# A change to a kernel

A Trainium2 kernel in raw Bass. Each change is traced through the code before it is run; then its result is given, and at the end why.

## The inputs

From the reference program:

~~~python
kernel_name = 'mk_adaln_d1_jaxref_r4_25defa'
_drawn_inputs = setup_inputs
def setup_inputs(seed: int=0):
    np.random.seed(seed)
    _w = jnp.asarray
    def _L0_attn_setup():
        import jax, jax.numpy as jnp
        import numpy as np
        B, S, D = (2, 512, 256)
        H = 16
        HD = D // H
        WINDOW = 128
        SCALE = HD ** (-0.5)
        def _local_mask(seq_len):
            idx = jnp.arange(seq_len)
            band = jnp.abs(idx[:, None] - idx[None, :]) <= WINDOW // 2
            return jnp.where(band, 0.0, -jnp.inf).astype(jnp.float32)
        key = jax.random.key(seed)
        ks = jax.random.split(key, 5)
        x = jax.random.normal(ks[0], (B, S, D), dtype=jnp.float32)
        w_qkv = jax.random.normal(ks[1], (D, 3 * D), dtype=jnp.float32) * D ** (-0.5)
        b_qkv = jax.random.normal(ks[2], (3 * D,), dtype=jnp.float32) * 0.02
        w_out = jax.random.normal(ks[3], (D, D), dtype=jnp.float32) * D ** (-0.5)
        b_out = jax.random.normal(ks[4], (D,), dtype=jnp.float32) * 0.02
        return {'x': x, 'w_qkv': w_qkv, 'b_qkv': b_qkv, 'w_out': w_out, 'b_out': b_out}
    _L0_attn_in = _L0_attn_setup()
    def _L0_ffn_setup():
        import jax, jax.numpy as jnp
        import numpy as np
        B, S, H, I = (2, 512, 256, 128)
        E, K, G, TG = (64, 8, 8, 4)
        SCALE = 2.5
        CAP = 256
        key = jax.random.key(seed)
        ks = jax.random.split(key, 6)
        hidden_states = jax.random.normal(ks[0], (B, S, H), jnp.float32)
        gate_w = jax.random.normal(ks[1], (E, H), jnp.float32) * 0.02
        gate_bias = jax.random.normal(ks[2], (E,), jnp.float32) * 0.02
        w_gate = jax.random.normal(ks[3], (E, H, I), jnp.float32) * (1.0 / np.sqrt(H))
        w_up = jax.random.normal(ks[4], (E, H, I), jnp.float32) * (1.0 / np.sqrt(H))
        w_down = jax.random.normal(ks[5], (E, I, H), jnp.float32) * (1.0 / np.sqrt(I))
        return {'hidden_states': hidden_states, 'gate_w': gate_w, 'gate_bias': gate_bias, 'w_gate': w_gate, 'w_up': w_up, 'w_down': w_down}
    _L0_ffn_in = _L0_ffn_setup()
    _L0_c = _w((lambda *s: np.random.randn(*s).astype(np.float32) * 0.05)(8, 256))
    _L0_wmod = _w((lambda *s: np.random.randn(*s).astype(np.float32) * 0.05)(256, 6 * 256) * 256 ** (-0.5))
    _d = {'L0_attn_x': _L0_attn_in['x'], 'L0_attn_w_qkv': _L0_attn_in['w_qkv'], 'L0_attn_b_qkv': _L0_attn_in['b_qkv'], 'L0_attn_w_out': _L0_attn_in['w_out'], 'L0_attn_b_out': _L0_attn_in['b_out'], 'L0_ffn_gate_w': _L0_ffn_in['gate_w'], 'L0_ffn_gate_bias': _L0_ffn_in['gate_bias'], 'L0_ffn_w_gate': _L0_ffn_in['w_gate'], 'L0_ffn_w_up': _L0_ffn_in['w_up'], 'L0_ffn_w_down': _L0_ffn_in['w_down'], 'L0_c': _L0_c, 'L0_wmod': _L0_wmod}
    _x0 = _d['L0_attn_x']
    _d['L0_attn_x'] = jax.random.normal(jax.random.fold_in(jax.random.key(seed), 1), (8, 512, 256), dtype=_x0.dtype)
    del _x0
    return _d
def setup_inputs(seed=0):
    import zlib
    import numpy as np
    out = dict(_drawn_inputs(seed))
    spreads = {}
    factors = {'L0_attn_b_qkv': 4.962, 'L0_attn_b_out': 5.555}
    for name, (base, spread) in spreads.items():
        noise = np.random.default_rng([zlib.crc32(name.encode()), seed]).standard_normal(out[name].shape)
        drawn = base * np.exp(spread * noise) if base else spread * noise
        out[name] = jnp.asarray(drawn.astype(out[name].dtype))
    for name, factor in factors.items():
        out[name] = (out[name] * factor).astype(out[name].dtype)
    return out
~~~

## The kernel

This version passes the check below. Parts that the changes do not touch are left out, as marked.

~~~python
from contextlib import ExitStack
import concourse.bass as bass
from concourse import mybir
F32 = mybir.dt.float32
BF16 = mybir.dt.bfloat16
F16 = mybir.dt.float16
I32 = mybir.dt.int32
I16 = mybir.dt.int16
U32 = mybir.dt.uint32
ALU = mybir.AluOpType
ACT = mybir.ActivationFunctionType
AX_X = mybir.AxisListType.X
P = 128
B, S, D = 8, 512, 256
H, HD, BAND = 16, 16, 64
E, K, G, TG = 64, 8, 8, 4
CAP, I = 256, 128
N = B * S
T = S // P
C = D // P
U = T + 1
KW = S + 2 * BAND
QUADS, HQ = H // 4, 4
SLOTS = QUADS * U
EG = E // G
SCALE = float(HD) ** -0.5
EPS = 1e-5
ROUTE_SCALE = 2.5
HW = D + E + 4
IDCOL = D + E
SLOTROWS = E * CAP
BEHIND = float(1 << 19)
NEG = -1e30
TAKEN = -3e38
PAIRS = [(0, 0), (0, 1), (1, 0), (1, 1), (0, 2), (2, 0)]
MROW = len(PAIRS) * HD
KROWS = MROW + 2
NPT = 4
TURN = (0, 2, 1, 3)
PER = dict(
# ... lines 41 to 46 left out
AT = dict(
# ... lines 48 to 61 left out
BEHIND_IT = dict(
# ... lines 63 to 77 left out
LAST_BUT_ONE = dict(
# ... lines 79 to 93 left out
LAST_BUT_TWO = dict(
# ... lines 95 to 109 left out
SECOND = dict(
# ... lines 111 to 123 left out
def in_turn(bt, n, per):
    if bt.b > 1:
        return divmod(n, per)
    half, r = divmod(n, 2 * per)
    k, j = divmod(r, 2)
    return 2 * half + j, k
def steps(name, now, slot):
    for b, table, where in ((now.b + 1, SECOND if now.b == 0 else AT, slot), (now.b + 2, AT, slot - SLOTS)):
        for k, s in enumerate(table[name] if b < B else ()):
            if s == where:
                yield batch(b), k
def at(name, slot):
    return [k for k, s in enumerate(AT[name]) if s == slot]
def behind(name, now, slot):
    for b, where in ((now.b - 2, slot + SLOTS), (now.b - 1, slot)):
        table = BEHIND_IT if b < B - 3 else LAST_BUT_TWO if b == B - 3 else LAST_BUT_ONE
        for k, s in enumerate(table[name] if b >= 0 else ()):
            if s == where:
                yield batch(b), k
TWO_SENDS = (3, 4, 5, 7, 9, 10, 12, 13, 14, 16, 18, 19)
FIRST_SEND = BEHIND_IT["key"][0] + 1
SENDS = {slot: 1 + (slot % SLOTS in TWO_SENDS) for slot in range(FIRST_SEND, FIRST_SEND + SLOTS)}
assert sum(SENDS.values()) == T * K
SENDS_OF = [SENDS] * B
SENDS_OF[B - 4] = {slot: 2 for slot in range(FIRST_SEND, FIRST_SEND + T * K // 2)}
LATE_SEND = LAST_BUT_TWO["key"][0] + 1
SENDS_OF[B - 3] = {slot: 2 for slot in range(LATE_SEND, LATE_SEND + T * K // 2)}
SENDS_OF[B - 2] = {slot: 2 for slot in range(max(LATE_SEND + T * K // 2 - SLOTS, LAST_BUT_ONE["key"][0] + 1), SLOTS)}
SENDS_OF[B - 1] = {}
def sends(now, slot):
    for b, where in ((now.b - 3, slot + 2 * SLOTS), (now.b - 2, slot + SLOTS), (now.b - 1, slot)):
        if b >= 0 and where in SENDS_OF[b]:
            first = sum(n for s, n in SENDS_OF[b].items() if s < where)
            yield batch(b), range(first, min(first + SENDS_OF[b][where], T * K))
HALVES = (slice(0, T // 2), slice(T // 2, T))
ROUTE_PARTS = [0, 3, 7, 11, 14, 17, 20, 23, 27, 31, 32, 36, 38]
class Batch:
    def __init__(self, b, half, par):
        self.b, self.half, self.par = b, half, par
def batch(b):
    return Batch(b, b // 2, b % 2)
def build(nc, x, w_qkv, b_qkv, w_out, b_out, gate_w, gate_bias, w_gate, w_up, w_down, c, wmod, out):
    with ExitStack() as ctx:
        sems = {name: ctx.enter_context(nc.semaphore("s_" + name)) for name in PER}
        def sem(name):
            return ctx.enter_context(nc.semaphore(name))
        def ps(name, n=512):
            return ctx.enter_context(nc.psum_tensor(name, [P, n], F32))
        def dram(name, shape, dt=F32):
            return nc.dram_tensor(name, shape, dt, kind="Internal").ap()
        def hold(eng, s, v):
            if not isinstance(v, int):
                eng.compute_val(v)
                eng.wait_ge(s_const, NCONST)
            eng.wait_ge(s, v)
        def need(eng, s, v):
            if not isinstance(v, int) or v > 0:
                eng.wait_ge(s, v)
        def after(eng, name, bt, k, apart=False):
            v = bt.b * PER[name] + k
            if isinstance(v, int) and v <= 0:
                return
            if apart or eng is nc.sync or eng is nc.gpsimd:
                hold(eng, sems[name], v)
            else:
                eng.wait_ge(sems[name], v)
        def parts_stored(eng, b, j):
            if b >= 0:
                eng.wait_ge(parts_st[j], 16 * (b + 1))
        def part_made(eng, bt, j, k):
            order = 6 * (j // 2) + 2 * k + j % 2 if bt.b <= 1 else 3 * j + k
            after(eng, "part", bt, order + 1)
        s_par = sem("params_loaded")
        s_cin = sem("c_loaded")
        s_wm1 = sem("wmod_of_first_norm_loaded")
        s_wm2 = sem("rest_of_wmod_loaded")
        s_wq = sem("projection_weights_loaded")
        s_const = sem("constants_made")
        s_pe0 = sem("start_products")
        s_v0 = sem("start_vector_steps")
        s_a0 = sem("start_scalar_steps")
        s_ones = sem("rows_of_ones_loaded")
        s_mod_st = sem("mod_rows_stored")
        s_zero = sem("accumulators_zeroed")
        parts_st = [sem(f"parts_stored{j}") for j in range(4)]
        x_ld = [sem("x_loaded_even"), sem("x_loaded_odd")]
        sent = [sem("rows_sent_even"), sem("rows_sent_odd")]
        s_blank = sem("blank_rows_made")
        s_blank_st = sem("blank_rows_stored")
        s_ix2 = sem("operand_constants")
        s_v1 = sem("gate_steps")
        s_fg = sem("gate_rows_loaded")
        s_bo = sem("out_bias_steps")
        def sbt(stack, name, shape, dt=F32):
            return stack.enter_context(nc.sbuf_tensor(name, shape, dt))
        ident = sbt(ctx, "ident", [P, P])
        ACCROWS = N + CAP
        ZCOLS = ACCROWS * D // B // P // 2
        bS = [ps("scores0"), ps("scores1")]
        bST = [ps("scoresT0"), ps("scoresT1")]
        bO = ps("outT")
        bT = ps("turns")
        bA = ps("stageA")
        bC = ps("stageC")
        parts_d = [dram(f"parts_d{i}", [2, 3, D, S], BF16) for i in range(2)]
        mod_d = dram("mod_d", [B, 5, D])
# ... lines 230 to 236 left out
        before = sb("before", [P, P], BF16)
# ... lines 238 to 270 left out
        MT = sb("MT", [32, P], BF16)
        PT = [sb(f"PT{i}", [P, 2, 2 * P]) for i in range(NPT)]
# ... lines 273 to 314 left out
        NW, NX, NY = 36, 12, 6
        WEIGHTS_BEHIND = 19
# ... lines 317 to 331 left out
        NF = 8
# ... lines 333 to 347 left out
        ACC = [e % 3 if e < 54 else e % 2 for e in range(E)]
        NCONST = 29
        NSET = 4
        BLANKS = 32
        BLANK_AT = {0: [0, 0, 1, 1, 2, 2, 3, 4, 5, 14, 15, 16, 17, 18], 1: [0, 1, 2, 3, 4, 5, 6, 7, 8, 13, 14, 15]}
        BLANKS_FIRST = BLANKS - sum(len(v) for v in BLANK_AT.values())
        FILLS = {3: [0, 1], 4: [2, 3], 0: [4, 5], 1: [6, 7], 2: []}
        LATE = dict(onT=(bA, bST[0]), op=(bST[1], bO), h2T=(bA, bST[0]), lg=(bC, bS[0]), cnt=(bT, bS[1]))
        LATE_ROUTE = PER["route"] - 2 * (T // 2)
        empty_rows = slots_d.rearrange("(h p q e) c -> h q p (e c)", h=2, p=P, e=4)
        def blank_rows(eng, n):
            h, q = divmod(n, BLANKS // 2)
            eng.dma_start(empty_rows[h, q], blank[:, h].rearrange("p e c -> p (e c)")).then_inc(s_blank_st, 16)
        FIRST = (bS[0], bS[1], bST[0], bST[1])
        def sub_no(bt, j, k):
            return (4 * (j // 2) + 2 * k + j % 2 if bt.b <= 1 else 2 * j + k) + 1
        def stage(bt, j):
            return bC if bt.b == 1 and j % 2 else bA
        def load_side(eng, bt, half, which):
            heads = slice(half * H // 2, (half + 1) * H // 2)
            rows = slice(half * P, (half + 1) * P)
            stack, lo = ((Qs, 0), (Ks, BAND))[which]
            for n, pair in enumerate(PAIRS):
                src = parts_d[bt.par][which, pair[which], rows, :].rearrange("(h d) s -> d h s", d=HD)
                eng.dma_start(stack[bt.par][n:MROW:len(PAIRS), heads, lo:lo + S], src
                              ).then_inc(sems[("qk_ld", "qk_ld1")[half]], 16)
        def rows_added(eng, e):
            eng.wait_ge(mo["y_st"][e % NY], 32 * (e // NY + 1))
        block = ctx.enter_context(nc.Block())
        def ahead_of(now, nxt, g, u):
            q = g + 1 + (u >= U - 2)
            return (now, q) if q < QUADS else (nxt, q - QUADS)
        def batches(body):
            for b in range(B):
                body(batch(b - 1) if b > 0 else None, batch(b), batch(b + 1) if b < B - 1 else None)
        @block.sync
        def _(sp):
# ... lines 385 to 389 left out
            sp.dma_start(bqk[:], b_qkv[0:4 * P].rearrange("(c p) -> p c", p=P),
                         allow_slow_non_contiguous=True).then_inc(s_wq, 16)
            sp.dma_start(wm[:, :, 2 * D:6 * D], wmod.rearrange("(c p) n -> p c n", p=P)[:, :, 2 * D:6 * D]
                         ).then_inc(s_wm2, 16)
            sp.dma_start(bvc[:], b_qkv[2 * D:3 * D].rearrange("(c p) -> p c", p=P),
                         allow_slow_non_contiguous=True).then_inc(s_par, 16)
            sp.dma_start(bo[:], bc(b_out, D)).then_inc(s_par, 16)
            sp.dma_start(gb[:], bc(gate_bias, E)).then_inc(s_par, 16)
# ... lines 398 to 406 left out
            def zero_acc(bt):
                i = slice(bt.b, bt.b + 1)
                if bt.b == 0:
                    sp.dma_start(acc_d[0][N:ACCROWS, :].rearrange("(p r) d -> p (r d)", p=P), zero[:, 0:CAP * D // P]
                                 ).then_inc(s_zero, 16)
                for k in range(1, 3):
                    for h in range(2):
                        dst = acc_d[k].rearrange("r d -> (r d)").rearrange("(b h p n) -> b h p n", b=B, h=2, p=P)[i, h]
                        sp.dma_start(dst.rearrange("o p n -> p (o n)"), zero[:]).then_inc(s_zero, 16)
            def load_w(e, n):
                sp.dma_start(wgu[n][:, 0], w_gate[e].rearrange("o (c p) i -> p (o c) i", p=P)).then_inc(mo["w_ld"][n], 16)
                sp.dma_start(wgu[n][:, 1], w_up[e].rearrange("o (c p) i -> p (o c) i", p=P)).then_inc(mo["w_ld"][n], 16)
                sp.dma_start(wd[n][:], w_down[e].rearrange("o i d -> i (o d)")).then_inc(mo["w_ld"][n], 16)
            def load_x(bt):
                after(sp, "xn", bt, 0)
                row = x[bass.ds(bt.b, 1)] if not isinstance(bt.b, int) else x[bt.b:bt.b + 1]
                sp.dma_start(xt[:], row.rearrange("o (t p) d -> p (o t) d", p=P)).then_inc(x_ld[bt.par], 16)
            def load_c(bt):
                after(sp, "h2", bt, 0)
                after(sp, "xs", bt, 0)
                i = bass.ds(bt.b, 1) if not isinstance(bt.b, int) else slice(bt.b, bt.b + 1)
                sp.dma_start(xc[:], x[i].rearrange("o (t p) d -> p (o t) d", p=P)).then_inc(sems["c_ld"], 16)
                sp.dma_start(mr[:], mod_d[i, 0:4, :].rearrange("o k d -> o (k d)").to_broadcast([P, 4 * D])
                             ).then_inc(sems["c_ld"], 16)
            def store_parts(bt, j):
                part_made(sp, bt, j, 2)
                if j == 0:
                    after(sp, "qk_ld", bt, 0)
                    after(sp, "qk_ld1", bt, 0)
                f = TURN[j]
                dst = parts_d[bt.par][f // 2, :, (f % 2) * P:(f % 2 + 1) * P, :]
                sp.dma_start(dst.rearrange("k p s -> p k s"), parts[:, j, :, :]).then_inc(parts_st[j], 16)
            def load_stack(bt, half, sides=range(2)):
                for which in sides:
                    parts_stored(sp, bt.b, 2 * half + which)
                if bt.b == 1:
                    sp.wait_ge(s_pe0, 6)
                if bt.b >= 2:
                    after(sp, "STp", Batch(bt.b - 1, 0, 0), 0)
                for which in sides:
                    load_side(sp, bt, half, which)
            def body(prev, now, nxt):
                for slot in range(SLOTS):
                    g, u = divmod(slot, U)
                    for bt, _ in steps("load_x", now, slot):
                        load_x(bt)
                    if not prev and slot == 13:
                        store_mod()
                    if now.b == 1 and slot == 0:
                        sp.wait_ge(s_mod_st, 48)
                    if slot == 0 and prev:
                        load_c(prev)
                    for bt, j in steps("store", now, slot):
# ... lines 460 to 465 left out
                    for bt, _ in behind("x1_store", now, slot):
                        store_x1(bt)
                    if not nxt and slot >= 1:
                        early_w(now, slot)
            def early_w(now, slot):
                if slot == 1:
                    after(sp, "pv", now, 0)
                    after(sp, "vp", Batch(now.b + 1, 0, 0), 0)
                    for j in range(4):
                        parts_stored(sp, now.b, j)
                after(sp, "exp", now, 2 * slot)
                load_w(slice(slot - 1, slot), slot - 1)
            def store_x1(bt):
                after(sp, "xs", bt, 1)
                sp.dma_start(acc_d[0][bt.b * S:(bt.b + 1) * S, :].rearrange("(t p) d -> p t d", p=P), x1[:]
                             ).then_inc(sems["x1_st"], 16)
            def store_mod():
                sp.wait_ge(s_v0, 10)
                sp.dma_start(mod_d[:, 0:5:4, :], gates[:, 0, :, :]).then_inc(s_mod_st, 16)
                sp.dma_start(mod_d[:, 3, :], sil[:, 2, :]).then_inc(s_mod_st, 16)
                sp.dma_start(mod_d[:, 1:3, :], gates[:, 1, :, :]).then_inc(s_mod_st, 16)
# ... lines 487 to 491 left out
            load_stack(first, 1)
            batches(body)
            last = batch(B - 1)
            load_c(last)
            rows = slots_d.rearrange("(h p e) c -> p h e c", h=2, p=P)
            def load_f2():
                rows_added(sp, max(e for e in range(E) if ACC[e] == 2))
                for b in range(B):
                    sp.dma_start(f2[b][:], acc_d[2][b * S:(b + 1) * S, :].rearrange("(p t) d -> p t d", p=P)
                                 ).then_inc(mo["f2_ld"], 16)
            def load_slots(e):
                if e >= NX:
                    rows_added(sp, e - NX)
                sp.dma_start(xg[e % NX][:], rows[:, :, e, :]).then_inc(mo["x_ld"][e % NX], 16)
            after(sp, "pv", batch(B), 0)
            for n in range(WEIGHTS_BEHIND, NW):
                load_w(slice(n, n + 1), n)
            store_x1(last)
            for i in range(2):
                sp.wait_ge(sent[i], 16 * T * K * B // 2)
            for e in range(NX):
                load_slots(e)
            for e in range(E):
                if NX <= e + 8 < E:
                    load_slots(e + 8)
                if e + NW < E:
                    sp.wait_ge(mo["yp"], e + 1)
                    load_w(slice(e + NW, e + NW + 1), e)
                if e == E - 5:
                    load_f2()
            sp.dma_start(fg[:], mod_d[:, 4, :].unsqueeze(0).to_broadcast([P, B, D])).then_inc(s_fg, 16)
            for e in range(E - NY, E):
                rows_added(sp, e)
            def load_f(i, n):
                for k in range(2):
                    sp.dma_start(fa[n][:, k], acc_d[k][0:N, :].rearrange("(b p t) d -> b p t d", b=B, p=P)[i]
                                 .rearrange("o p t d -> p (o t) d")).then_inc(mo["f_ld"][n], 16)
            def store_f(i, n):
                sp.dma_start(out[i].rearrange("o (p t) d -> p (o t) d", p=P), fa[n][:, 0]).then_inc(mo["f_st"], 16)
# ... lines 531 to 542 left out
        def _(pool):
            gp = nc.gpsimd
            n = [0]
            last_slot = pool.to_reg(SLOTROWS - 1)
            last_acc = pool.to_reg(ACCROWS - 1)
            def const(ins):
                ins.then_inc(s_const, 1)
                n[0] += 1
                pool.wait_ge(s_const, n[0])
            const(gp.memset(half_c[:], -0.5))
            const(gp.memset(ident[:], 0.0))
            const(gp.affine_select(out=ident[:], in_=ident[:], compare_op=ALU.not_equal, fill=1.0, base=0,
                                   pattern=[[-1, P]], channel_multiplier=1))
            const(gp.tensor_copy(identb[:], ident[:]))
            const(gp.tensor_scalar(minus[:, 0, :], ident[:], -1.0 / SCALE, None, ALU.mult))
            const(gp.tensor_scalar(minus[:, 1, :], ident[:], -1.0, None, ALU.mult))
            pool.wait_ge(s_blank, 1)
            gp.iota(blank[:, :, :, IDCOL].bitcast(I32), pattern=[[P, 2], [0, 4]], base=N, channel_multiplier=1).then_inc(s_blank, 1)
            def a_rstd(bt):
                after(pool, "aggr", bt, T)
                after(pool, "xn", bt, 0)
                gp.tensor_scalar(ve[:], mv[:, :, 1], EPS, None, ALU.add).then_inc(sems["rstd"], 1)
                after(pool, "rstd", bt, 1)
                gp.tensor_tensor(rs[:], ve[:], half_c[:], ALU.pow).then_inc(sems["rstd"], 1)
                gp.tensor_scalar(nmean[:], mv[:, :, 0], -1.0, None, ALU.mult).then_inc(sems["rstd"], 1)
                after(pool, "rstd", bt, 3)
                gp.tensor_tensor(nmean[:], nmean[:], rs[:], ALU.mult).then_inc(sems["rstd"], 1)
            def c_rstd(bt, half):
                ts = HALVES[half]
                after(pool, "aggr2", bt, ts.stop)
                after(pool, "xn2", bt, 0)
                gp.tensor_scalar(ve2[:, ts], mv2[:, ts, 1], EPS, None, ALU.add).then_inc(sems["rstd2"], 1)
                after(pool, "rstd2", bt, 4 * half + 1)
                gp.tensor_tensor(rs2[:, ts], ve2[:, ts], half_c[:, ts], ALU.pow).then_inc(sems["rstd2"], 1)
                gp.tensor_scalar(nmean2[:, ts], mv2[:, ts, 0], -1.0, None, ALU.mult).then_inc(sems["rstd2"], 1)
                after(pool, "rstd2", bt, 4 * half + 3)
                gp.tensor_tensor(nmean2[:, ts], nmean2[:, ts], rs2[:, ts], ALU.mult).then_inc(sems["rstd2"], 1)
            def send(bt, i):
                if bt.b == B - 1 and i % (T // 2 * K) == 0:
                    half = i // (T // 2 * K)
                    after(pool, "key", bt, 2 * half + 2)
                    after(pool, "idc", bt, half + 1)
                    after(pool, "route", bt, LATE_ROUTE * (half + 1))
                    after(pool, "h2", bt, 2 * half + 2)
                elif i == 0:
                    pool.wait_ge(s_blank_st, 16 * BLANKS)
                    after(pool, "key", bt, 2)
                    after(pool, "idc", bt, 1)
                    after(pool, "route", bt, PER["route"])
                    after(pool, "h2", bt, 4)
                t, k = divmod(i, K)
                pool.indirect_dma_start(
                    out=slots_d[:, :], in_=H2[bt.par][:, t, :], in_offset=None,
                    out_offset=bass.IndirectOffsetOnAxis(ap=dest[bt.par][:, t, k:k + 1], axis=0),
                    bounds_check=last_slot, oob_is_err=False).then_inc(sent[bt.par], 16)
            def send_some(bt, rows, now, slot):
                for n, i in enumerate(rows):
                    if n == 0:
                        after(pool, "exp", now, 2 * slot)
                    else:
                        after(pool, "pv", now, 2 * slot)
                    send(bt, i)
            def body(prev, now, nxt):
                for slot in range(SLOTS):
                    g, u = divmod(slot, U)
                    for bt, _ in steps("a_rstd", now, slot):
                        a_rstd(bt)
                    for bt, half in behind("c_rstd", now, slot):
                        c_rstd(bt, half)
                    for bt, rows in sends(now, slot):
                        send_some(bt, rows, now, slot)
            a_rstd(batch(0))
            const(gp.memset(onesb[:], 1.0))
# ... lines 616 to 625 left out
            const(gp.iota(enum[:], pattern=[[0, T], [1, E]], base=0, channel_multiplier=0,
                          allow_small_or_imprecise_dtypes=True))
            const(gp.memset(lowerg[:], 1.0))
            const(gp.affine_select(out=lowerg[:], in_=lowerg[:], compare_op=ALU.is_gt, fill=0.0, base=0,
# ... lines 630 to 659 left out
            def scatter(e):
                for h in range(2):
                    pool.indirect_dma_start(
                        out=acc_d[ACC[e]][:, :], in_=ys[e % NY][:, h, :], in_offset=None,
                        out_offset=bass.IndirectOffsetOnAxis(ap=xg[e % NX][:, h, IDCOL:IDCOL + 1].bitcast(U32), axis=0),
                        bounds_check=last_acc, oob_is_err=True, compute_op=ALU.add).then_inc(mo["y_st"][e % NY], 16)
            after(pool, "x1_st", Batch(B, 0, 0), 0)
            pool.wait_ge(s_zero, 16 * (4 * B + 1))
# ... lines 668 to 674 left out
        def _(act):
# ... lines 676 to 678 left out
            def a_norm(bt):
                after(act, "rstd", bt, 4)
                after(act, "hTp", bt, 0)
                for t in range(T):
                    sc_.activation(xn[:, t, :], xt[:, t, :], ACT.Identity, scale=rs[:, t:t + 1], bias=nmean[:, t:t + 1]
                                   ).then_inc(sems["xn"], 1)
            def a_hT(bt, k, bank=bA):
                after(act, "hTp", bt, k + 1)
                after(act, "mcol", bt, 1)
                after(act, "vp", bt, 0)
                sc_.activation(hT[:, k, BAND:BAND + S], bank[:, :], ACT.Identity, scale=mcol[:, 2 + k:3 + k],
                               bias=mcol[:, k:k + 1]).then_inc(sems["hT"], 1)
            def a_part(bt, j, k, bank=bA):
                if k == 0:
                    after(act, "proj", bt, j + 1)
                    parts_stored(act, bt.b - 1, j)
                else:
                    after(act, "sub", bt, sub_no(bt, j, k - 1))
                f = TURN[j]
                sc_.activation(parts[:, j, k, :], bank[:, :], ACT.Identity, scale=SCALE if f < 2 else 1.0,
                               bias=bqk[:, f:f + 1]).then_inc(sems["part"], 1)
            def a_v(bt, j):
                after(act, "vp", bt, j + 1)
                if bt.b >= 2:
                    after(act, "pv", Batch(bt.b - 1, 0, 0), 0)
                us = slice(2 * j, min(2 * j + 2, U))
                nu = us.stop - us.start
                sc_.activation(Va[bt.par][:, us, :, 0:HD], bA[:, 0:nu * D].rearrange("p (u h d) -> p u h d", u=nu, d=HD),
                               ACT.Copy).then_inc(sems["v"], 1)
            def exps(bt, g, u, p):
                m = 10 * g + 2 * u + p
                after(act, "STp", bt, m + 1)
                after(act, "pv", bt, m - NPT + 1)
                w = P if u in (0, U - 1) else 2 * P
                src = bST[m % 2][:, 0:2 * w].rearrange("p (h q) -> p h q", h=2)
                sc_.activation(PT[m % NPT][:, :, 0:w], src, ACT.Exp).then_inc(sems["exp"], 1)
            def take_mT(bt, g):
                after(act, "mTp", bt, g + 1)
                after(act, "mrow_ld", bt, 16 * g)
                sc_.activation(MT[:], bT[0:32, 0:P // 2].bitcast(BF16), ACT.Copy).then_inc(sems["mT"], 1)
                after(act, "mT", bt, g + 1)
                act.dma_start(Qs[bt.par][MROW:KROWS, HQ * g:HQ * g + HQ, :].rearrange("a h q -> a (h q)"),
                              MT[:]).then_inc(sems["mrow_ld"], 16)
            def take_oT(bt, g):
                after(act, "pv", bt, 10 * g + 10)
                after(act, "oTp", bt, g)
                sc_.activation(OTs[:], bO[:, :], ACT.Copy).then_inc(sems["oTs"], 1)
            def c_onT(bt, k, bank=bC):
                after(act, "onTp", bt, k + 1)
                after(act, "op", bt, 0)
                if bt.b == 0:
                    act.wait_ge(s_mod_st, 48)
                sc_.activation(onT[:, k, :], bank[:, :], ACT.Copy).then_inc(sems["onT"], 1)
            def c_xhat(bt, half):
                need(act, sent[bt.par], 16 * T * K * (bt.b // 2))
                after(act, "h2Tp", bt, 0)
                after(act, "rstd2", bt, 4 * half + 4)
                for t in range(T)[HALVES[half]]:
                    sc_.activation(H2[bt.par][:, t, 0:D], x1[:, t, :], ACT.Identity, scale=rs2[:, t:t + 1],
                                   bias=nmean2[:, t:t + 1]).then_inc(sems["xn2"], 1)
            def c_h2T(bt, k, bank=bC):
                after(act, "h2Tp", bt, k + 1)
                after(act, "lg", bt, 0)
                sc_.activation(h2T[:, k, :], bank[:, :], ACT.Copy).then_inc(sems["h2T"], 1)
            def c_ex(bt):
                after(act, "lg", bt, 1)
                after(act, "route", bt, 0)
                sc_.activation(ex[:], bC[:, 0:T * E], ACT.Exp, scale=-1.0).then_inc(sems["ex"], 1)
            store_blank = lambda n: blank_rows(act, n)
            def body(prev, now, nxt):
                for slot in range(SLOTS):
# ... lines 750 to 754 left out
                    exps(now, g, u, 1)
                    if u == 2 and (g < QUADS - 1 or nxt):
                        take_mT(*((now, g + 1) if g < QUADS - 1 else (nxt, 0)))
                    if u == 0 and (g > 0 or prev):
                        take_oT(*((now, g - 1) if g > 0 else (prev, QUADS - 1)))
                    for bt, _ in steps("a_norm", now, slot):
# ... lines 761 to 803 left out
            for h in range(2):
# ... lines 805 to 810 left out
                sc_.activation(ex[:, 2 * h * E:2 * (h + 1) * E], LATE["lg"][h][:, 0:2 * E], ACT.Exp, scale=-1.0
                               ).then_inc(sems["ex"], 1)
            def take_x(e):
                act.wait_ge(mo["xTp"], 2 * e + 1)
                need(act, mo["gp"], e - 1)
                sc_.activation(xgT[e % 2][:, 0, :], bS[e % 2][:, 0:CAP], ACT.Copy).then_inc(mo["xTc"], 1)
            def silu(e):
                act.wait_ge(mo["gp"], e + 1)
                need(act, mo["hm"], e - 1)
                sc_.activation(sg[e % 2][:], bST[e % 2][:, 0:CAP], ACT.Silu).then_inc(mo["sg"], 1)
            def scale_y(e):
                act.wait_ge(mo["yp"], e + 1)
                if e >= NY:
                    rows_added(act, e - NY)
                yb = bO if e % 2 == 0 else bT
                for h in range(2):
                    sc_.activation(ys[e % NY][:, h, :], yb[:, h * D:(h + 1) * D], ACT.Copy,
                                   scale=xg[e % NX][:, h, D + e:D + e + 1]).then_inc(mo["yc"], 1)
            take_x(0)
            for e in range(E):
                silu(e)
                if e < E - 1:
                    take_x(e + 1)
                if e > 0:
                    scale_y(e - 1)
            scale_y(E - 1)
        @block.tensor
        def _(pe):
            mm = nc.tensor.matmul
            pe.wait_ge(s_const, 3)
            pe.wait_ge(s_v0, 3)
            for k in range(C):
                nc.tensor.transpose(bA[:, k * B:(k + 1) * B], sil[:, 2, k * P:(k + 1) * P], ident[0:B, 0:B]
                                    ).then_inc(s_pe0, 1)
            pe.wait_ge(s_v0, 4)
            pe.wait_ge(s_wm1, 16)
            for n in range(4):
                col = (n // 2) * D + (n % 2) * P
                for k in range(C):
                    last = mm(bT[:, n * B:(n + 1) * B], wm[:, k, col:col + P], silT[:, k, :], start=(k == 0), stop=(k == C - 1))
            last.then_inc(s_pe0, 1)
            def turn_gw():
                for k in range(C):
                    last = nc.tensor.transpose(bC[:, k * E:(k + 1) * E], gw[:, k * P:(k + 1) * P], ident[0:E, 0:E])
                last.then_inc(s_pe0, 1)
            def gate_sums():
                pe.wait_ge(s_wm2, 16)
                for n, bank in enumerate(bST):
                    for q, col in enumerate(((2, 5), (3, 4))[n]):
                        for k in range(C):
                            last = mm(bank[0:B, q * D:(q + 1) * D], silT[:, k, :], wm[:, k, col * D:(col + 1) * D],
                                      start=(k == 0), stop=(k == C - 1))
                    last.then_inc(s_pe0, 1)
            def value_bias():
                pe.wait_ge(s_bo, 1)
                for k in range(C):
                    last = mm(bC[:, 0:D], bvw[:, k, :], wo[:, k, :], start=(k == 0), stop=(k == C - 1))
                last.then_inc(s_pe0, 1)
            def a_hT(bt, k, bank=bA):
                after(pe, "xn", bt, T)
                if k == 0:
                    after(pe, "v", bt, 0)
                elif bank is bA:
                    after(pe, "hT", bt, k)
                for t in range(T):
                    last = nc.tensor.transpose(bank[:, t * P:(t + 1) * P], xn[:, t, k * P:(k + 1) * P], ident[:])
                last.then_inc(sems["hTp"], 1)
            def a_proj(bt, j, bank=bA):
# ... lines 879 to 888 left out
                for k in range(C):
                    last = mm(bank[:, :], wqkv[:, k, f * P:(f + 1) * P], hT[:, k, BAND:BAND + S], start=(k == 0), stop=(k == C - 1))
                last.then_inc(sems["proj"], 1)
            def a_sub(bt, j, k, bank=bA):
                part_made(pe, bt, j, k)
                mm(bank[:, :], minus[:, 0 if TURN[j] < 2 else 1, :], parts[:, j, k, :], start=False, stop=(k == 1),
                   skip_group_check=True).then_inc(sems["sub"], 1)
            def a_v(bt, j):
                if j == 0 and bt.b > 0:
                    after(pe, "part", bt, 12)
                elif j > 0:
                    after(pe, "v", bt, j)
                for i, u in enumerate(range(2 * j, min(2 * j + 2, U))):
                    for k in range(C):
                        last = mm(bA[:, i * D:(i + 1) * D], hT[:, k, u * P:(u + 1) * P], wqkv[:, k, 2 * D:3 * D],
                                  start=(k == 0), stop=(k == C - 1))
                last.then_inc(sems["vp"], 1)
            def fills(bt, g, ks):
                if not ks:
                    return
                if g == 0 and ks[0] == 0:
                    after(pe, "qk_ld", bt, 192)
                if g == QUADS // 2 and ks[0] == 0:
# ... lines 912 to 921 left out
            def turn_m(bt, g):
                after(pe, "m2", bt, 2 * g + 2)
                after(pe, "on", bt, g - 1)
                nc.tensor.transpose(bT[:, 0:P // 2].bitcast(BF16), M2[:], identb[:]).then_inc(sems["mTp"], 1)
            def qrange(u):
                return max(u - 1, 0) * P, min(u + 1, T) * P
# ... lines 928 to 957 left out
            def turn_o(bt, g):
                after(pe, "oTs", bt, g + 1)
                after(pe, "mT", *((bt, g + 2) if g < QUADS - 1 else (Batch(bt.b + 1, 0, 0), 1)))
                for t in range(T):
                    last = nc.tensor.transpose(bT[:, t * P:(t + 1) * P], OTs[:, t * P:(t + 1) * P], ident[:])
                last.then_inc(sems["oTp"], 1)
            def turn_o_last(bt):
                after(pe, "oTs", bt, QUADS)
                after(pe, "on", bt, QUADS - 1)
                for t in range(T):
                    last = nc.tensor.transpose(bT[:, t * P:(t + 1) * P], OTs[:, t * P:(t + 1) * P], ident[:])
                last.then_inc(sems["oTp"], 1)
            def c_onT(bt, k, bank=bC):
                after(pe, "on", bt, QUADS)
                if bank is bC and k == 0:
                    after(pe, "key", bt, -1)
                elif bank is bC:
                    after(pe, "onT", bt, k)
                for t in range(T):
                    last = nc.tensor.transpose(bank[:, t * P:(t + 1) * P], on[:, t, k * P:(k + 1) * P], ident[:])
                last.then_inc(sems["onTp"], 1)
# ... lines 979 to 992 left out
            def c_h2T(bt, k, bank=bC):
                after(pe, "h2", bt, 4)
                if bank is bC and k == 0:
                    after(pe, "t1", bt, 2)
                elif bank is bC:
                    after(pe, "h2T", bt, k)
                for t in range(T):
                    last = nc.tensor.transpose(bank[:, t * P:(t + 1) * P], H2[bt.par][:, t, k * P:(k + 1) * P], ident[:])
                last.then_inc(sems["h2Tp"], 1)
            def c_lg(bt):
                after(pe, "h2T", bt, C)
                for t in range(T):
                    for k in range(C):
                        last = mm(bC[:, t * E:(t + 1) * E], h2T[:, k, t * P:(t + 1) * P], gwT[:, k, :],
                                  start=(k == 0), stop=(k == C - 1))
                last.then_inc(sems["lg"], 1)
            def e_cnt(bt, bank=bC):
                after(pe, "ex", bt, 1)
                after(pe, "pre", bt, T + 1)
                mm(bank[:, 0:T * E], before[:], selb[:], start=True, stop=False)
                mm(bank[:, 0:T * E], onesb[0:1, :], enum[:], start=False, stop=False)
                mm(bank[:, 0:T * E], ones64[:], Spre[:, 0:T, :].rearrange("p t e -> p (t e)"), start=False, stop=True
                   ).then_inc(sems["cntp"], 1)
# ... lines 1016 to 1083 left out
            def turn_half(bank, rows):
                for k in range(C):
                    for i in range(2):
                        at = (2 * k + i) * P
                        turned = nc.tensor.transpose(bank[:, at:at + P], rows(i, slice(k * P, (k + 1) * P)), ident[:])
                return turned
            def late_onT(h):
                after(pe, "on", last, QUADS)
                turn_half(LATE["onT"][h], lambda i, d: on[:, 2 * h + i, d]).then_inc(sems["onTp"], 1)
            def late_op(h):
                after(pe, "onT", last, h + 1)
                bank = LATE["op"][h]
                mm(bank[:, :], onesb[0:3, :], bo3[0:3, :, :].rearrange("p i d -> p (i d)"), start=True, stop=False,
                   skip_group_check=True)
                for i in range(2):
                    t = 2 * h + i
                    for k in range(C):
                        prod = mm(bank[:, i * D:(i + 1) * D], onT[:, k, t * P:(t + 1) * P], wo[:, k, :],
                                  start=False, stop=(k == C - 1), skip_group_check=True)
                prod.then_inc(sems["op"], 1)
            def late_h2T(h):
                after(pe, "h2", last, 2 * h + 2)
                turn_half(LATE["h2T"][h], lambda i, d: H2[last.par][:, 2 * h + i, d]).then_inc(sems["h2Tp"], 1)
            def late_lg(h):
                after(pe, "h2T", last, h + 1)
                if h == 0:
                    after(pe, "key", last, -1)
                for i in range(2):
                    t = 2 * h + i
                    for k in range(C):
                        prod = mm(LATE["lg"][h][:, i * E:(i + 1) * E], h2T[:, k, t * P:(t + 1) * P], gwT[:, k, :],
                                  start=(k == 0), stop=(k == C - 1))
                prod.then_inc(sems["lg"], 1)
            def late_cnt(h):
                after(pe, "pre", last, 3 + 2 * h)
                bank, n = LATE["cnt"][h], 2 * E
                mm(bank[:, 0:n], before[:], selb[:, h * n:(h + 1) * n], start=True, stop=False)
                mm(bank[:, 0:n], onesb[0:1, :], enum[:, 0:n], start=False, stop=False)
                mm(bank[:, 0:n], ones64[:], Spre[:, 2 * h:2 * h + 2, :].rearrange("p t e -> p (t e)"), start=False,
                   stop=True).then_inc(sems["cntp"], 1)
            late_onT(0)
            late_onT(1)
# ... lines 1126 to 1130 left out
            for h in range(2):
                late_cnt(h)
            def turn_x(e):
                par = e % 2
                pe.wait_ge(mo["x_ld"][e % NX], 16 * (e // NX + 1))
                if e == 1:
                    after(pe, "key", batch(B - 1), 4)
                need(pe, mo["xTc"], e - 1)
                need(pe, mo["xTd"], e - 1)
                for k, bank in ((0, bS[par]), (1, bA if par == 0 else bC)):
                    for h in range(2):
                        last = nc.tensor.transpose(bank[:, h * P:(h + 1) * P], xg[e % NX][:, h, k * P:(k + 1) * P],
                                                   ident[:])
                    last.then_inc(mo["xTp"], 1)
            def expert(e):
                par = e % 2
                pe.wait_ge(mo["xTc"], e + 1)
                pe.wait_ge(mo["xTd"], e + 1)
                pe.wait_ge(mo["w_ld"][e % NW], 48 * (e // NW + 1))
                need(pe, mo["hm"], e - 1)
                for a in range(2):
                    for k in range(C):
                        last = mm(bST[par][:, a * CAP:(a + 1) * CAP], wgu[e % NW][:, a, k, :], xgT[par][:, k, :],
                                  start=(k == 0), stop=(k == C - 1))
                last.then_inc(mo["gp"], 1)
            def expert_out(e):
                par = e % 2
                pe.wait_ge(mo["hm"], e + 1)
                need(pe, mo["yc"], 2 * e - 2)
                yb = bO if par == 0 else bT
                for h in range(2):
                    last = mm(yb[:, h * D:(h + 1) * D], hm[par][:, h * P:(h + 1) * P], wd[e % NW][:], start=True, stop=True)
                last.then_inc(mo["yp"], 1)
            turn_x(0)
            for e in range(E):
                expert(e)
                if e < E - 1:
                    turn_x(e + 1)
                if e > 0:
                    expert_out(e - 1)
            expert_out(E - 1)
        @block.vector
        def _(dve):
            v = nc.vector
            def a_stats(bt, half):
                ts = range(2 * half, 2 * half + 2)
                if half == 0:
                    dve.wait_ge(x_ld[bt.par], bt.half * 16 + 16)
                for t in ts:
                    v.bn_stats(stats[:, t, :], xt[:, t, :]).then_inc(sems["stats"], 1)
                after(dve, "rstd", bt, 0, apart=True)
                for t in ts:
                    after(dve, "stats", bt, t + 1, apart=True)
                    v.bn_aggr(mv[:, t, :], stats[:, t, :]).then_inc(sems["aggr"], 1)
            def a_mod(bt):
                after(dve, "hT", bt, 0)
                i = bt.b if isinstance(bt.b, int) else None
                src = modT[:, i, :] if i is not None else modT[:, bass.ds(bt.b, 1), :].rearrange("p o n -> p (o n)")
                v.tensor_copy(mcol[:], src).then_inc(sems["mcol"], 1)
            def maxima(bt, g, ks):
                for n in ks:
# ... lines 1192 to 1196 left out
                    for i in range(2):
                        at = 2 * (8 * g + n) + i
                        after(dve, "smax", bt, at - 1, apart=True)
                        h = 2 * pr + i
                        ins = v.tensor_tensor_reduce(out=junk[:, i, :], in0=bS[n % 2][:, i * 2 * P:(i + 1) * 2 * P],
# ... lines 1202 to 1204 left out
            def split_m(bt, g):
                after(dve, "mTp", bt, g)
                after(dve, "smax", bt, 16 * (g + 1))
                flat = mrowmax[:, :, :].rearrange("p h t -> p (h t)")
                v.tensor_scalar(M2[:, 0:16], flat, -1.0, None, ALU.mult).then_inc(sems["m2"], 1)
                after(dve, "m2", bt, 2 * g + 1)
                v.scalar_tensor_tensor(M2[:, 16:32], flat, -1.0, M2[:, 0:16], ALU.mult, ALU.subtract
                                       ).then_inc(sems["m2"], 1)
            def norm_o(bt, g):
                after(dve, "oTp", bt, g + 1)
                if g == 0:
                    after(dve, "onTp", bt, 0)
                after(dve, "on", bt, g)
                src = bT[:, :].rearrange("p (t h d) -> p t h d", t=T, d=32)
                v.reciprocal(rec[:], src[:, :, :, HD]).then_inc(sems["rec"], 1)
                after(dve, "rec", bt, g + 1)
                v.tensor_tensor(on[:, :, g * 64:(g + 1) * 64].rearrange("p t (h d) -> p t h d", d=HD), src[:, :, :, 0:HD],
                                rec[:, :, :].unsqueeze(3).to_broadcast([P, T, HQ, HD]), ALU.mult).then_inc(sems["on"], 1)
            def c_x1(bt, n, bank=bC):
                after(dve, "op", bt, n + 1)
                after(dve, "x1_st", bt, 0)
                after(dve, "stats2", bt, 0)
                after(dve, "c_ld", bt, 32)
                dst = x1[:, 2 * n:2 * n + 2, :]
                v.tensor_tensor(dst, bank[:, :].rearrange("p (t d) -> p t d", t=2),
                                mr[:, 0, :].unsqueeze(1).to_broadcast([P, 2, D]), ALU.mult).then_inc(sems["t1"], 1)
                after(dve, "t1", bt, n + 1)
                v.tensor_tensor(dst, dst, xc[:, 2 * n:2 * n + 2, :], ALU.add).then_inc(sems["x1"], 1)
            def c_stats(bt, half):
                ts = range(2 * half, 2 * half + 2)
                after(dve, "x1", bt, half + 1)
                for t in ts:
                    v.bn_stats(stats2[:, t, :], x1[:, t, :]).then_inc(sems["stats2"], 1)
                after(dve, "rstd2", bt, 0, apart=True)
                for t in ts:
                    after(dve, "stats2", bt, t + 1, apart=True)
                    v.bn_aggr(mv2[:, t, :], stats2[:, t, :]).then_inc(sems["aggr2"], 1)
            def c_norm(bt, half):
                ts = HALVES[half]
                rows = H2[bt.par][:, ts, 0:D]
                after(dve, "xn2", bt, ts.stop)
                for k in range(2):
                    if k == 1:
                        after(dve, "h2", bt, 2 * half + 1)
                    v.tensor_tensor(rows, rows, mr[:, 2 - k, :].unsqueeze(1).to_broadcast([P, T // 2, D]),
                                    (ALU.mult, ALU.add)[k]).then_inc(sems["h2"], 1)
            def c_xs(bt):
                after(dve, "xn2", bt, T)
                v.tensor_tensor(x1[:], x1[:], mr[:, 3, :].unsqueeze(1).to_broadcast([P, T, D]), ALU.mult
                                ).then_inc(sems["xs"], 1)
            def out_bias(part):
# ... lines 1256 to 1269 left out
                else:
                    v.tensor_scalar(bo3[:, 0, :], selb[:], ident[:, 0:1], None, ALU.mult).then_inc(s_bo, 1)
                    dve.wait_ge(s_bo, 7)
                    v.scalar_tensor_tensor(bo3[:, 0, :], bo3[:, 1, :], ident[:, 1:2], bo3[:, 0, :], ALU.mult, ALU.add
# ... lines 1274 to 1285 left out
                def step(op, *args, **kw):
                    after(dve, "route", bt, done[0], apart=op in (v.max, v.match_replace))
                    op(*args, **kw).then_inc(sems["route"], 1)
                    done[0] += 1
# ... lines 1290 to 1360 left out
                def step(op, *args, **kw):
                    after(dve, "route", bt, done[0], apart=op in (v.max, v.match_replace))
                    op(*args, **kw).then_inc(sems["route"], 1)
                    done[0] += 1
# ... lines 1365 to 1370 left out
                def pick(t):
                    tt = tmp[:, t * G:(t + 1) * G, :].rearrange("p g e -> p (g e)")
                    rr = rep[:, t * G:(t + 1) * G, :].rearrange("p g e -> p (g e)")
                    step(v.max, top8[:, t, :], tt)
                    step(v.match_replace, rr, top8[:, t, :], tt, TAKEN)
# ... lines 1376 to 1497 left out
            def setup(ins):
                ins.then_inc(s_ix2, 1)
                nset[0] += 1
# ... lines 1501 to 1536 left out
                c_stats(last, n)
            c_norm(last, 0)
            c_norm(last, 1)
            late_route(last, 0)
            late_key(last, 0)
            late_route(last, 1)
            late_key(last, 1)
            c_xs(last)
            def take_x(e):
                dve.wait_ge(mo["xTp"], 2 * e + 2)
                need(dve, mo["gp"], e - 1)
                bank = bA if e % 2 == 0 else bC
                v.tensor_copy(xgT[e % 2][:, 1, :], bank[:, 0:CAP]).then_inc(mo["xTd"], 1)
            def hidden(e):
                dve.wait_ge(mo["sg"], e + 1)
                need(dve, mo["yp"], e - 1)
                v.tensor_tensor(hm[e % 2][:], bST[e % 2][:, CAP:2 * CAP], sg[e % 2][:], ALU.mult).then_inc(mo["hm"], 1)
            take_x(0)
            for e in range(E):
                if e < E - 1:
                    take_x(e + 1)
                hidden(e)
            dve.wait_ge(s_fg, 16)
            dve.wait_ge(mo["f2_ld"], 16 * B)
            for b in range(B):
                a = fa[b % NF]
                dve.wait_ge(mo["f_ld"][b % NF], 32 * (b // NF + 1))
                v.tensor_tensor(a[:, 0], a[:, 0], a[:, 1], ALU.add).then_inc(mo["fsum"], 1)
                dve.wait_ge(mo["fsum"], 3 * b + 1)
                v.tensor_tensor(a[:, 0], a[:, 0], f2[b][:], ALU.add).then_inc(mo["fsum"], 1)
                dve.wait_ge(mo["fsum"], 3 * b + 2)
                v.tensor_tensor(a[:, 0], a[:, 0], fg[:, b, :].unsqueeze(1).to_broadcast([P, T, D]), ALU.mult
                                ).then_inc(mo["fsum"], 1)
_INS = ["L0_attn_x", "L0_attn_w_qkv", "L0_attn_b_qkv", "L0_attn_w_out", "L0_attn_b_out", "L0_ffn_gate_w",
        "L0_ffn_gate_bias", "L0_ffn_w_gate", "L0_ffn_w_up", "L0_ffn_w_down", "L0_c", "L0_wmod"]
def kernel(**inputs):
    import numpy as np
    import concourse.bacc as bacc
    from concourse.bass_utils import run_bass_kernel_spmd
    nc = bacc.Bacc("TRN2", target_bir_lowering=False, num_devices=1)
    arrays, args = {}, []
    for name in _INS:
        a = np.ascontiguousarray(inputs[name])
        arrays[name + "_dram"] = a
        args.append(nc.dram_tensor(name + "_dram", a.shape, mybir.dt.from_np(a.dtype), kind="ExternalInput").ap())
    out = nc.dram_tensor("out_dram", (B, S, D), F32, kind="ExternalOutput").ap()
# ... lines 1583 to 1586 left out
~~~

## The check

Each version is built for the chip and then run in the instruction-level simulator with its race detector on. The run must end, and the outputs must be finite and agree with the reference within bounds. A version can fail by a data race, a semaphore race, a deadlock, NaN or inf, wrong values, a read of memory that it has not written, or a refusal by the build. The simulator fills memory that was never written with NaN and refuses most reads of bytes that still belong to an earlier tile. The race detector takes semaphore waits and drains, with what follows from them, as order. Queue order serves between TensorE's matmuls and transposes, except in the row-tile case below; on another engine it does not order a compute instruction's write after an earlier compute instruction's read, whatever the distance. It also counts as data races, when nothing orders them, two engines on one PSUM bank and 32-partition quadrant, reads included; two matmuls from different row tiles of one tiling mode into one bank and quadrant; and two Pool instructions in which different Q7 cores both read or both write the same 16 partitions, the cores being counted from each operand's start partition. A wait on an engine's compute instruction covers its earlier compute instructions. Most reads of SBUF or PSUM bytes last written under another tensor's name are refused, padding included.

## Change 1, to the kernel above

~~~diff
--- before.py
+++ after.py
@@ -155,6 +155,7 @@
         if b >= 0 and where in SENDS_OF[b]:
             first = sum(n for s, n in SENDS_OF[b].items() if s < where)
             yield batch(b), range(first, min(first + SENDS_OF[b][where], T * K))
+MOST = 20
 HALVES = (slice(0, T // 2), slice(T // 2, T))
 ROUTE_PARTS = [0, 3, 7, 11, 14, 17, 20, 23, 27, 31, 32, 36, 38]
 class Batch:
@@ -208,6 +209,7 @@
         parts_st = [sem(f"parts_stored{j}") for j in range(4)]
         x_ld = [sem("x_loaded_even"), sem("x_loaded_odd")]
         sent = [sem("rows_sent_even"), sem("rows_sent_odd")]
+        s_most = sem("most_rows_of_last_batch_sent")
         s_blank = sem("blank_rows_made")
         s_blank_st = sem("blank_rows_stored")
         s_ix2 = sem("operand_constants")
@@ -507,8 +509,9 @@
             for n in range(WEIGHTS_BEHIND, NW):
                 load_w(slice(n, n + 1), n)
             store_x1(last)
+            sp.wait_ge(s_most, 16 * MOST)
             for i in range(2):
-                sp.wait_ge(sent[i], 16 * T * K * B // 2)
+                sp.wait_ge(sent[i], 16 * (T * K * B // 2 - (MOST if i == last.par else 0)))
             for e in range(NX):
                 load_slots(e)
             for e in range(E):
@@ -594,7 +597,8 @@
                 pool.indirect_dma_start(
                     out=slots_d[:, :], in_=H2[bt.par][:, t, :], in_offset=None,
                     out_offset=bass.IndirectOffsetOnAxis(ap=dest[bt.par][:, t, k:k + 1], axis=0),
-                    bounds_check=last_slot, oob_is_err=False).then_inc(sent[bt.par], 16)
+                    bounds_check=last_slot, oob_is_err=False
+                    ).then_inc(s_most if bt.b == B - 1 and i < MOST else sent[bt.par], 16)
             def send_some(bt, rows, now, slot):
                 for n, i in enumerate(rows):
                     if n == 0:
@@ -827,11 +831,14 @@
                     sc_.activation(ys[e % NY][:, h, :], yb[:, h * D:(h + 1) * D], ACT.Copy,
                                    scale=xg[e % NX][:, h, D + e:D + e + 1]).then_inc(mo["yc"], 1)
             take_x(0)
-            for e in range(E):
+            silu(0)
+            take_x(1)
+            scale_y(0)
+            for e in range(1, E):
                 silu(e)
                 if e < E - 1:
                     take_x(e + 1)
-                if e > 0:
+                if e > 1:
                     scale_y(e - 1)
             scale_y(E - 1)
         @block.tensor
@@ -1161,12 +1168,20 @@
                 for h in range(2):
                     last = mm(yb[:, h * D:(h + 1) * D], hm[par][:, h * P:(h + 1) * P], wd[e % NW][:], start=True, stop=True)
                 last.then_inc(mo["yp"], 1)
+            def idle_products(n):
+                for i in range(n):
+                    mm(bO[:, 0:P], ident[:], ident[:], start=True, stop=True)
+            pe.wait_ge(s_most, 16 * MOST)
+            idle_products(76)
             turn_x(0)
-            for e in range(E):
+            expert(0)
+            turn_x(1)
+            expert_out(0)
+            for e in range(1, E):
                 expert(e)
                 if e < E - 1:
                     turn_x(e + 1)
-                if e > 0:
+                if e > 1:
                     expert_out(e - 1)
             expert_out(E - 1)
         @block.vector
@@ -1552,7 +1567,9 @@
                 need(dve, mo["yp"], e - 1)
                 v.tensor_tensor(hm[e % 2][:], bST[e % 2][:, CAP:2 * CAP], sg[e % 2][:], ALU.mult).then_inc(mo["hm"], 1)
             take_x(0)
-            for e in range(E):
+            hidden(0)
+            take_x(1)
+            for e in range(1, E):
                 if e < E - 1:
                     take_x(e + 1)
                 hidden(e)
~~~

### Trace

1. The hunks in order.
- Constant `MOST = 20`.
- New semaphore `s_most`.
- SP: before `load_slots`, a wait of `16 * MOST` on `s_most`; the `sent[i]` total drops by MOST for `last.par`.
- Pool: `send` increments `s_most` instead of `sent[bt.par]` for batch 7, i < 20.
- ACT: expert 0 is peeled, `scale_y(0)` moves ahead of `silu(1)`.
- PE: wait on `s_most`, 76 products of `ident` into `bO[:, 0:P]`, and `expert_out(0)` moved ahead of `expert(1)`.
- DVE: `hidden(0)` moves ahead of `take_x(1)`.

2. Counts. T=4, K=8, B=8, so a batch has 32 sends and each parity has 128. `last.par` is 7 % 2 = 1. `sent[1]` now gets batches 1, 3 and 5 in full (96 sends) plus 12 of batch 7, which is 108 x 16 = 1728. The SP wait is 16 * (128 - 20) = 1728. `sent[0]` stays at 2048. `s_most` gets 20 x 16 = 320, and both of its waits are 320. Every one of these waits needs the full total, so no subset of the unordered DMA increments can meet it. The Trainium skill's DMA page warns that two transfers in flight on one semaphore may fill an intermediate count; a wait on the full total is free of that.

3. Does another wait on `sent[1]` see a changed meaning? `c_xhat` for batch 7 waits 16*32*3 = 1536, exactly batches 1, 3 and 5. Batch 7's sends need `h2` of batch 7, which follows that `c_xhat`, so none of them can fill the count early. Moving 20 of them to another semaphore only takes increments away later. late_key, e_key and the Pool's tail are partly left out; any wait there for batch 7's `dest` precedes the sends, and no printed line waits for `sent[1]` beyond 1728.

4. Can PE hang on `s_most`? `SENDS_OF[B - 1] = {}`, so batch 7's sends lie in Pool's tail, whose lines are left out. Send 0 waits for `key` 2, `idc` 1, `LATE_ROUTE` and `h2` 2. Send 16 waits for `key` 4, `idc` 2, 2*`LATE_ROUTE` and `h2` 4. Sends 17 to 19 add no waits. These come from DVE's `c_norm` (`h2`), `late_route` and `late_key`, the last two fed by `late_lg`, ACT's exponentials and `late_cnt(0)` and `late_cnt(1)`. PE issues both counts before its new wait. DVE issues `late_key(last, 1)` before its expert `take_x(0)`. No visible condition of sends 0..19 needs an expert product, so the wait is met.

5. Can SP's extra wait block? SP has issued `store_x1(last)` and the weights by then. `s_most` depends on Pool and DVE only, and the same sends were needed by the old wait. Together the two waits still cover all 256 sends before `slots_d` is read. This closes.

6. `idle_products` writes bank bO. Who reads it last? In the tail `op=(bST[1], bO)`: `late_op(1)` writes bO and DVE's `c_x1` for n = 1 reads it. DVE's printed loop ends with `c_stats(last, n)`, and `c_stats` for half 1 waits for `x1` 2, so it follows that read. `c_norm(last, 0)` comes later and raises `h2`. PE waited for `h2` in `late_h2T`, and `s_most` implies send 16's `h2` 4 besides. ACT's `take_oT` read of bO for the last group precedes `oTs` at QUADS, on which `turn_o_last` waited. The reads are therefore ordered before the first idle product. bT and bS[1] hold the counts, bC and bS[0] the logits; none is bO.

7. Who touches bO next? `expert_out(0)` on PE with `start=True` over columns 0:256 and 256:512. The two writers are TensorE on the same full tile, and the PSUM page says its matmuls complete in program order. The idle products have no reader. With `start=True` in `expert_out(0)`, old data and bits do not enter the result. ACT reads bO only after `yp` 1, incremented by that later product.

8. Operands of the idle product: `ident` is fp32 [128, 128] in SBUF, in both places, and the output is 128 fp32 columns (512 bytes) in one bank. PE waited for `s_const` 3, which covers the `affine_select` that finishes `ident`. No later printed line writes it. Legal and ordered.

9. First trips of the expert loops, looking for a cycle.
- PE: `turn_x(0)` makes xTp 2; ACT and DVE take it, xTc 1 and xTd 1.
- PE: `expert(0)` makes gp 1. `turn_x(1)` needs `key` 4 and its load, making xTp 4.
- ACT: `silu(0)` on gp 1 makes sg 1. DVE: `hidden(0)` on sg 1 makes hm 1.
- PE: `expert_out(0)` waits hm 1 and makes yp 1.
- ACT: `take_x(1)` on xTp 3 makes xTc 2, then `scale_y(0)` on yp 1 makes yc 2. DVE: `take_x(1)` on xTp 4 makes xTd 2.
- PE: `expert(1)` needs xTc 2 and xTd 2, both produced with no later PE work.
So there is no cycle.

10. Next trip, e = 1. `turn_x(2)` needs xTc 1 and xTd 1. ACT does `silu(1)` on gp 2 and `take_x(2)` on xTp 5; DVE does `take_x(2)` on xTp 6, then `hidden(1)` on sg 2. At e = 2 PE runs `expert(2)` with xTc 3, xTd 3 and hm 1, `turn_x(3)`, then `expert_out(1)` on hm 2. ACT's `scale_y(1)` waits yp 2. From here the order equals the old steady state. In a middle trip, e = 30, `expert_out(29)` follows `turn_x(31)`, needs hm 30 and yc 56; ACT has reached `scale_y(28)` in trip 29, giving yc 58. At e = 63 `expert_out(62)` runs, then 63. Each expert is emitted once, on each engine.

11. Buffer reuse with the moved calls. `expert(2)` overwrites bST[0] after hm 1, and `hidden(0)` itself waited for `silu(0)`. `hidden(2)` overwrites hm[0] after yp 1. `take_x(2)` overwrites xgT[0] after gp 1. `expert_out(2)` overwrites bO after yc 2. Counts on one semaphore come from one engine in unchanged expert order, so their meanings stand.

12. `scale_y(0)` writes ys[0] earlier. Might ys lie over memory of an earlier phase whose readers were ordered only by the old waits? The waits it lost are gp 2 (`w_ld[1]`) and xTp 5 (`x_ld[2]`). It still stands after xTp 3, which includes `x_ld[0]` and `x_ld[1]`, issued by SP after all sends and `pv`. The transfer behind `x_ld[2]` is issued directly after these with no wait between. Through hm 1 it follows DVE's `c_xs`. Neither lost wait carried a distinct earlier reader. The scale column of xg[0] is covered by xTp.

13. `sp` uses `last.par` after `last = batch(B - 1)`, so the name is a Batch there. One more semaphore is added; with 36 for weights, 12 for rows and about a hundred others the total appears to fit in the 256 on the core, of which some are reserved, though part of the list is left out.

14. Weighing: results do not change, since the idle products are overwritten before any read. The riskiest new access is the idle write into bO, closed by `after(pe, "h2", last, 2 * h + 2)` behind `c_x1`. What remains is an unseen wait on `sent[1]` or the semaphore total. The forecast is that the version should pass.

Verdict before the run: it passes the check (chance of passing: 92 in 100).

### Result

The version passed the check. It also gave the right result on a Trainium2 chip.

## Why change 1 passed

A near version failed with a semaphore race:

~~~text
SemaphoreRace: PE (I-8635) waits for semaphore $169 rows_sent_odd >= 1856, which can be met by Pool (I-1627) (incremented it to 1552), Pool (I-1628) (incremented it to 1568), Pool (I-1629) (incremented it to 1584), Pool (I-1630) (incremented it to 1600), Pool (I-1631) (incremented it to 1616), Pool (I-1632) (incremented it to 1632), Pool (I-1633) (incremented it to 1648), Pool (I-1634) (incremented it to 1664), Pool (I-1635) (incremented it to 1680), Pool (I-1636) (incremented it to 1696), Pool (I-1637) (incremented it to 1712), Pool (I-1638) (incremented it to 1728), Pool (I-1639) (incremented it to 1744), Pool (I-1640) (incremented it to 1760), Pool (I-1641) (incremented it to 1776), Pool  [cut]
~~~

From that version to this one:

~~~diff
--- before.py
+++ after.py
@@ -156,4 +156,5 @@
             first = sum(n for s, n in SENDS_OF[b].items() if s < where)
             yield batch(b), range(first, min(first + SENDS_OF[b][where], T * K))
+MOST = 20
 HALVES = (slice(0, T // 2), slice(T // 2, T))
 ROUTE_PARTS = [0, 3, 7, 11, 14, 17, 20, 23, 27, 31, 32, 36, 38]
@@ -209,4 +210,5 @@
         x_ld = [sem("x_loaded_even"), sem("x_loaded_odd")]
         sent = [sem("rows_sent_even"), sem("rows_sent_odd")]
+        s_most = sem("most_rows_of_last_batch_sent")
         s_blank = sem("blank_rows_made")
         s_blank_st = sem("blank_rows_stored")
@@ -508,6 +510,7 @@
                 load_w(slice(n, n + 1), n)
             store_x1(last)
+            sp.wait_ge(s_most, 16 * MOST)
             for i in range(2):
-                sp.wait_ge(sent[i], 16 * T * K * B // 2)
+                sp.wait_ge(sent[i], 16 * (T * K * B // 2 - (MOST if i == last.par else 0)))
             for e in range(NX):
                 load_slots(e)
@@ -595,5 +598,6 @@
                     out=slots_d[:, :], in_=H2[bt.par][:, t, :], in_offset=None,
                     out_offset=bass.IndirectOffsetOnAxis(ap=dest[bt.par][:, t, k:k + 1], axis=0),
-                    bounds_check=last_slot, oob_is_err=False).then_inc(sent[bt.par], 16)
+                    bounds_check=last_slot, oob_is_err=False
+                    ).then_inc(s_most if bt.b == B - 1 and i < MOST else sent[bt.par], 16)
             def send_some(bt, rows, now, slot):
                 for n, i in enumerate(rows):
@@ -1168,9 +1172,6 @@
                 for i in range(n):
                     mm(bO[:, 0:P], ident[:], ident[:], start=True, stop=True)
-            for left in range(12, 0, -1):
-                pe.wait_ge(sent[last.par], 16 * (T * K * B // 2 - left))
-                idle_products(4)
-            pe.wait_ge(sent[last.par], 16 * T * K * B // 2)
-            idle_products(10)
+            pe.wait_ge(s_most, 16 * MOST)
+            idle_products(76)
             turn_x(0)
             expert(0)
~~~

The easiest place to break was PE's new wait on row transfers still in flight.

The near version had PE wait at partial counts: `pe.wait_ge(sent[last.par], 16 * (T * K * B // 2 - left))`. For left = 12 that is 16 × 116 = 1856, the value in the message. Batches 1, 3 and 5 account for 1536. The remaining 320 could come from any of the last batch's 32 sends, since Pool issues them without waiting for one another. The message lists Pool increments from 1552 upward as able to meet the wait.

The rule comes from the message and the check: where a wait counts DMA increments, an increment that it does not count must be ordered after the wait or after the increments that it counts. The DMA page gives the ground, because transfers complete independently and only a full total says that all have landed.

This version keeps the rule with `.then_inc(s_most if bt.b == B - 1 and i < MOST else sent[bt.par], 16)`. `s_most` receives exactly 20 × 16 = 320, and both of its waits ask for 320. `sent[1]` receives 96 + 12 = 108 sends, 1728, and SP asks for exactly that.

The idle products into `bO` are harmless. The `c_x1` read of that bank is ordered earlier through `h2`, and `expert_out(0)` overwrites the bank with `start=True` before ACT reads it.

The trace in hindsight. The forecast was right. Step 2 decided it: 320 and 1728 are full totals, so no subset of the sends meets either wait. Steps 6 and 7 closed the idle writes, and steps 9 to 11 the reordered first experts. A clause of step 5 is false: it says that `s_most` depends on Pool and DVE only, while the sends also need PE and ACT work, such as `late_lg`, ACT's exponentials and `late_cnt` in step 4 and `xn2` behind `h2`. Its conclusion stands, since PE issues its share before its new wait and the old wait needed the same sends. Steps 3, 4, 12 and 13 rested partly on left-out lines: Pool's tail, `late_key`, the buffer layout and the full semaphore list. The pass settles for the simulator that the sends are reached without deadlock, that the semaphores fit, and that the earlier `scale_y(0)` races with nothing. The chip run separately gave the right result.

To carry over. When an engine must wait part-way through a stream of independent DMAs, check that the wait equals the full total of everything that can increment its semaphore by then and is not ordered after the increments that the wait counts. If the early transfers move to their own semaphore, recount the remaining total on the old one.
